# Causal attention with biases, output projection, layer norms and a block-quantised linear

A Trainium2 kernel in raw Bass, and a series of changes to it. Each change is traced through the code, then its result is given.

The kernel is written with one instruction stream per engine, and semaphores give all the order between engines. A first phase projects Q, K and V per batch, applies the rotary factors and stores the results in DRAM. The second phase runs 8 head groups of 4 batches: SP loads stacks into four rotating buffers, PE computes maxima two batches ahead, scores and PV products, ACT takes exponentials, and DVE finds the shifts and normalises into `attn`. The third phase runs 16 steps as a software pipeline through `iterations3`, in which PE, ACT, DVE and Pool work on different steps in one iteration: transpose, output projection, layer norm, block quantisation, linear, layer norm. Its weights and inputs are loaded by SP into bytes that the second phase has finished with, and a transposed quantised weight `wq_T` is prepared once.

## The inputs

The reference program's inputs, by name, type and shape:

~~~text
L0_attn_hidden_states: float32 [4, 1024, 512]
L0_attn_Wq: float32 [512, 512]
L0_attn_Wk: float32 [512, 512]
L0_attn_Wv: float32 [512, 512]
L0_attn_Wo: float32 [512, 512]
L0_attn_learnable_bias: float32 [32, 256]
L0_attn_softmax_offset: float32 [32]
L0_ffn_weight: float32 [512, 512]
L0_ffn_bias: float32 [512]
~~~

## The kernel

This version passes the check below. Parts that the changes do not touch are left out, as marked.

~~~python
from contextlib import ExitStack
import numpy as np
import concourse.bass as bass
from concourse import mybir
FP32 = mybir.dt.float32
FP32R = mybir.dt.float32r
BF16 = mybir.dt.bfloat16
I32 = mybir.dt.int32
ALU = mybir.AluOpType
ACT = mybir.ActivationFunctionType
AX = mybir.AxisListType
P = 128
B, S, DM = 4, 1024, 512
H, D = 32, 16
HALF = D // 2
BIAS = 256
HG = 4
G = H // HG
TOK = B * S
NK = DM // P
CH = 512
NCH = S // CH
NB = S // P
BAND = 3 * P
EXT = 512
PARTS = 3
STACK = 6 * D
ROWS = STACK + PARTS
VW = 2 * D
NEG = -1.0e30
LOWEST = -3.0e38
EPS = 1.0e-5
QBLK = 32
TINY = 2.0 ** -124
Q_PART = (0, 0, 0, 1, 1, 2)
K_DMAS = ((0, 3), (3, 2), (5, 1))
TILES = [(c, J) for c in range(NCH) for J in range(4 * (c + 1))]
NT = len(TILES)
NU = 2 * NT
T_OF_CHUNK = (4, NT)
def tile_cols(T):
    c, J = TILES[T]
    i0 = max(P * J, CH * c)
    return c, J, i0, CH * (c + 1) - i0
def band_cols(T):
    c, J, i0, w = tile_cols(T)
    b0 = i0 - P * J
    return b0, max(0, min(BAND - b0, w))
BANDED = [T for T in range(NT) if band_cols(T)[1]]
NBAND = len(BANDED)
def max_units():
    out = []
    for I in range(NB):
        end = P * (I + 1)
        if end <= CH:
            out.append((I, 0, end))
        else:
            cut = min(end - BAND, CH)
            out += [(I, 0, cut), (I, cut, end)]
    return out
MAX_UNITS = max_units()
NMU = len(MAX_UNITS)
NM = HG * NMU
AHEAD = 2
SPREAD = 22
def units_behind(u):
    return range(min(NM, NM * u // SPREAD), min(NM, NM * (u + 1) // SPREAD))
PV_LEFT, EVAC_LEFT, OT_LEFT = 1, 2, 5
EVAC_0, OT_0, MT = 10, 12, 23
MISC = {}
# ... lines 71 to 73 left out
    MISC[(_b, "O0")] = len(MISC)
    MISC[(_b, "M")] = len(MISC)
    if _b == B - 1:
        MISC[(_b, "O1")] = len(MISC)
NMISC = len(MISC)
def misc_before(g, b, kind, last):
    skipped = sum(last and (bb, "M") in MISC and MISC[(bb, "M")] < MISC[(b, kind)]
                  for bb in range(B - AHEAD, B))
    return g * NMISC + AHEAD + MISC[(b, kind)] - skipped
def ahead(g, b, k=AHEAD):
    return (g, b + k) if b + k < B else (g + 1, b + k - B)
def ring(base, k, depth):
    return base + max(k - depth + 1, 0)
FIRST = 1
W3 = 2
N3 = TOK // P // W3
LEAD = 4
class Step3:
    def __init__(self, pair, k):
        self.s, self.par, self.turn = 2 * pair + k, k % 2, pair + k // 2
        self.exists = not isinstance(self.s, int) or 0 <= self.s < N3
def iterations3(eng, body, weight=None):
    for i in range(-LEAD, 0):
        if weight and i == -1:
            weight()
        body(lambda j: Step3(0, i + j))
    with eng.Fori(0, (N3 - LEAD) // 2 - 1) as pair:
        for k in range(2):
            body(lambda j: Step3(pair, k + j))
    for i in range(N3 - LEAD - 2, N3):
        body(lambda j: Step3(0, i + j))
def build(nc, hT, h, wqT, wkT, wvT, woT, bias, bias_rev, offset, wff, bff, cos, sin, out):
    ctx = ExitStack()
    with ctx:
        def sb(name, shape, dt=FP32):
            return ctx.enter_context(nc.sbuf_tensor(name, shape, dt))
        def sem(name):
            return ctx.enter_context(nc.semaphore(name))
        def dram(name, shape, dt):
            return nc.dram_tensor(name, shape, dt).ap()
        q_parts = dram("q_parts", [PARTS, D, H, TOK], BF16)
        k_parts = dram("k_parts", [PARTS, D, H, TOK], BF16)
        v_dram = dram("v_dram", [TOK, H * VW], FP32)
        ext_dram = dram("ext_dram", [H, EXT], FP32)
        extk_dram = dram("extk_dram", [H, EXT], FP32)
        extr_dram = dram("extr_dram", [2, H, EXT], FP32)
        toep_q = dram("toep_q", [H, P, BAND], FP32)
        toep_k = dram("toep_k", [H, P, BAND], FP32)
        toep_r = dram("toep_r", [2, H, P, BAND], FP32)
        attn = sb("attn", [P, TOK // P, DM])
        q_stack = sb("q_stack", [P, 4, HG, S], BF16)
        k_stack = sb("k_stack", [P, 4, HG, S], BF16)
# ... lines 126 to 131 left out
        junk = sb("junk", [P, 2, BAND], BF16)
        work = sb("work", [P, 4, CH])
        ident = sb("ident", [P, P])
        ident16 = sb("ident16", [P, P], BF16)
        ident_r = sb("ident_r", [P, P], FP32R)
        ext_r = sb("ext_r", [H, 2, EXT], FP32R)
# ... lines 138 to 147 left out
        rden = sb("rden", [P, 2, 4, HG])
        ext_q = work[0:H, 0, :]
        ext_k = work[0:H, 1, :]
        ext_rest = work[0:H, 2:4, :]
        w_sb = attn[:, 0:12, :].rearrange("p (w k) n -> p w k n", w=3)
        hT_sb = attn[:, 12:20, :].rearrange("p (c k) t -> p c k t", c=2)
# ... lines 154 to 166 left out
        ps = ctx.enter_context(nc.psum_tensor("ps", [P, 8, CH], FP32))
# ... lines 168 to 173 left out
        def wide(i, half):
            return st3[i][:, half * W3 * DM:(half + 1) * W3 * DM].rearrange("p (w n) -> p w n", w=W3)
        wo_sb = st3[0].rearrange("p (k n) -> p k n", k=NK)
        wff_sb = st3[1].rearrange("p (k n) -> p k n", k=NK)
        h_in = [wide(2, 0), wide(2, 1)]
# ... lines 179 to 197 left out
        NQ = DM // QBLK
# ... lines 199 to 290 left out
        block = ctx.enter_context(nc.Block())
        def start_counters(eng, counters):
            for counter in counters:
                eng.sem_inc(counter, FIRST)
        def loop_and_peel(eng, n, body):
            with eng.Fori(0, n - 1) as i:
                body(i, False)
            body(n - 1, True)
        @block.sync
        def _(sp):
            start_counters(sp, parts_stored + v_stored + out_stored)
            def wait_then_address(signal, count):
                sp.wait_ge(signal, count)
                sp.sem_inc(sp_passed, 1)
            def load_hT(b, c):
                sp.dma_start(hT_sb[:, c, :, :],
                             hT.rearrange("(k p) t -> p k t", p=P)[:, :, bass.ds(b * S + c * CH, CH)])\
                    .then_inc(hT_loaded[c], 16)
# ... lines 309 to 325 left out
            def skew(vectors, at):
                return bass.AP(tensor=vectors.tensor, offset=at + P - 1, ap=[[EXT, H], [-1, P], [1, BAND]])
# ... lines 328 to 331 left out
            def phase1(b, last):
                for c in range(NCH):
# ... lines 334 to 344 left out
                    for t in range(4):
                        wait_then_address(v_ready, FIRST + b * 8 + c * 4 + t + 1)
                        sp.dma_start(
                            v_dram[bass.ds(b * S + c * CH + t * P, P), :].rearrange("p (h w) -> p h w", w=VW),
                            v_out[:, t % 2]).then_inc(v_stored[t % 2], 16)
                    if not last:
                        wait_then_address(proj_done, b * 24 + c * 12 + 12)
                        load_hT(b + 1, c)
            loop_and_peel(sp, B, phase1)
            for i in range(2):
                sp.wait_ge(parts_stored[i], FIRST + 16 * 6 * 16)
                sp.wait_ge(v_stored[i], FIRST + 16 * 16)
            sp.wait_ge(toep_stored, 16 * 4)
            def load_stack(g, b, buf):
                def rows(scr, s0, ns):
                    return scr[s0:s0 + ns, :, bass.ds(g * HG, HG), b * S:(b + 1) * S]\
                        .rearrange("s d h t -> (s d) h t")
                for r, s in enumerate(Q_PART):
                    sp.dma_start(q_stack[D * r:D * (r + 1), buf, :, :], rows(q_parts, s, 1))\
                        .then_inc(stack_loaded[buf], 16)
                for r, ns in K_DMAS:
                    sp.dma_start(k_stack[D * r:D * (r + ns), buf, :, :], rows(k_parts, 0, ns))\
                        .then_inc(stack_loaded[buf], 16)
            def load_v(g, b, buf):
                sp.dma_start(v_sb[:, buf, :, :],
                             v_dram[b * S:(b + 1) * S, bass.ds(g * HG * VW, HG * VW)]
                             .rearrange("(j p) w -> p j w", p=P)).then_inc(v_loaded[buf], 16)
            def load_bias_q(g, hl):
                sp.dma_start(bias_q[:, hl, :],
                             toep_q[bass.ds(g * HG + hl, 1), :, :].rearrange("a p c -> (a p) c"))\
                    .then_inc(bias_q_loaded[hl], 16)
            def load_bias_k(g, par):
                for s in range(2):
                    sp.dma_start(bias_r[:, bass.ds(par, 1), s, :, :].rearrange("p a h c -> p (a h) c").bitcast(FP32),
                                 toep_r[s, bass.ds(g * HG, 2), :, :].rearrange("h p c -> p h c"))\
                        .then_inc(bias_r_loaded, 16)
                sp.dma_start(bias_k[:, bass.ds(par, 1), :, :].rearrange("p a h c -> p (a h) c"),
                             toep_k[bass.ds(g * HG + 2, 2), :, :].rearrange("h p c -> p h c"))\
                    .then_inc(bias_k_loaded, 16)
            def load_shift(n, buf):
                wait_then_address(shift_split, n + 1)
                for s in range(PARTS):
                    sp.dma_start(q_stack[STACK + s:STACK + s + 1, buf, :, :]
                                 .rearrange("p h (i t) -> p (h i) t", t=P),
                                 shift_parts[:, s, :]).then_inc(shift_loaded[buf], 16)
# ... lines 390 to 399 left out
            def phase2(g, last):
                for b in range(B):
                    n = g * B + b
                    more = not (last and b >= B - AHEAD)
                    wait_then_address(scored, FIRST + n * NU)
                    if not (last and b >= 1):
                        gs, bs = ahead(g, b, 3)
                        load_stack(gs, bs, bs)
                    if b == 1 and not last:
                        load_bias_k(g + 1, (g + 1) % 2)
                    if not (last and b == B - 1):
                        wait_then_address(pv_done, FIRST + n * NT)
                        gv, bv = ahead(g, b, 1)
                        load_v(gv, bv, bv % 2)
                    if b == 1 and not last:
                        for hl in range(HG):
                            wait_then_address(max_read, (n + 2) * NM + (hl + 1) * NMU)
                            load_bias_q(g + 1, hl)
                    if more:
                        load_shift(n + 2, (b + 2) % B)
            loop_and_peel(sp, G, phase2)
            sp.wait_ge(scored, FIRST + 30 * NU)
            sp.dma_start(wo_sb, woT.rearrange("(k p) n -> p k n", p=P)).then_inc(wo_loaded, 16)
            sp.dma_start(wff_sb, wff.rearrange("(k p) n -> p k n", p=P)).then_inc(wff_loaded, 16)
            sp.wait_ge(max_read, 32 * NM)
            sp.dma_start(bff_sb, bff.partition_broadcast(P)).then_inc(bff_loaded, 16)
            def load_h(t):
                sp.dma_start(h_in[t.par],
                             h[bass.ds(t.s * W3 * P, W3 * P), :].rearrange("(w p) n -> p w n", p=P))\
                    .then_inc(h_loaded[t.par], 16)
            sp.wait_ge(scored, FIRST + 31 * NU)
            load_h(Step3(0, 0))
            load_h(Step3(0, 1))
            def iteration(at):
                if at(3).exists and at(5).exists:
                    wait_then_address(y_read, FIRST + at(3).s + 1)
                    load_h(at(5))
                t = at(0)
                if t.exists:
                    wait_then_address(out_ready, FIRST + W3 * t.s + W3)
                    sp.dma_start(out[bass.ds(t.s * W3 * P, W3 * P), :].rearrange("(w p) n -> p w n", p=P),
                                 res[t.par]).then_inc(out_stored[t.par], 16)
            iterations3(sp, iteration)
            for i in range(2):
                sp.wait_ge(out_stored[i], FIRST + 16 * N3 // 2)
        @block.tensor
        def _(pe):
            start_counters(pe, [scored, pv_done])
            def wait_bank(b, k):
                if k < 0:
                    pe.wait_ge(raw_ready, FIRST + b * 8)
                    pe.wait_ge(v_ready, FIRST + b * 8)
                elif k % 12 < 8:
                    pe.wait_ge(raw_ready, FIRST + b * 8 + k // 12 * 4 + k % 12 // 2 + 1)
                else:
                    pe.wait_ge(v_ready, FIRST + b * 8 + k // 12 * 4 + k % 12 - 8 + 1)
            def phase1(b, last):
                for c in range(NCH):
                    pe.wait_ge(hT_loaded[c], (b + 1) * 16)
                    for i in range(12):
# ... lines 460 to 462 left out
                        if i % 4 == 0:
                            pe.wait_ge(w_loaded[i // 4], 16)
                        for kt in range(NK):
                            if i < 8:
                                m = ((i % 4) % 2) * 2 + (i % 4) // 2
                                lhsT = w_sb[:, i // 4, kt, m * P:(m + 1) * P]
                                rhs = hT_sb[:, c, kt, :]
                            else:
                                lhsT = hT_sb[:, c, kt, (i - 8) * P:(i - 7) * P]
                                rhs = w_sb[:, 2, kt, :]
                            mm = pe.matmul(ps[:, bank, :], lhsT, rhs, start=(kt == 0), stop=(kt == NK - 1))
                        mm.then_inc(proj_done, 1)
            loop_and_peel(pe, B, phase1)
            wait_bank(B, -1)
            pe.wait_ge(ident_ready, 5)
            pe.wait_ge(ones_set, 4)
            def maxima(g, b, n, ks, first=False):
                for k in ks:
                    I, c0, c1 = MAX_UNITS[k % NMU]
                    hl = k // NMU
                    if k == 0:
                        pe.wait_ge(stack_loaded[b], 16 * 9 * (g + 1))
                    if not first or n * NM + k >= 2:
                        pe.wait_ge(max_read, n * NM + k - 1)
                    pe.matmul(ps_max[:, k % 2, 0:c1 - c0], q_stack[0:STACK, b, hl, I * P:(I + 1) * P],
                              k_stack[0:STACK, b, hl, c0:c1], start=True, stop=True).then_inc(max_scored, 1)
            def scores(g, b, n, u):
                c, J, i0, w = tile_cols(u // 2)
                if u == 0:
                    pe.wait_ge(shift_loaded[b], 16 * PARTS * (g + 1))
                    pe.wait_ge(bias_r_loaded, 16 * 2 * (g + 1))
                pe.wait_ge(exp_done, FIRST + ring(g * B * NU, b * NU + u, 2))
                b0, bw = band_cols(u // 2)
                on_pe = bw and u % 2 == 0
                for hh in range(2):
                    hl = 2 * (u % 2) + hh
                    mm = pe.matmul(ps_s[:, u % 2, hh, 0:w], k_stack[0:ROWS, b, hl, J * P:(J + 1) * P],
                                   q_stack[0:ROWS, b, hl, i0:i0 + w], start=True, stop=not on_pe)
                    if on_pe:
                        for s in range(2):
                            rhs = bias_r[:, bass.ds(g % 2, 1), s, hh, b0:b0 + bw].rearrange("p a c -> p (a c)")
                            mm = pe.matmul(ps_s[:, 0, hh, 0:bw], ident_r[:, :], rhs,
                                           start=False, stop=(s == 1))
                mm.then_inc(scored, 1)
            def pv(g, b, n, T):
                c, J, i0, w = tile_cols(T)
                pe.wait_ge(exp_done, FIRST + n * NU + 2 * T + 2)
                if T == 0:
                    pe.wait_ge(v_loaded[b % 2], 16 * (g * 2 + b // 2 + 1))
                if J == 0:
                    pe.wait_ge(o_copied, FIRST + n * 2 + c)
                for hl in range(HG):
                    mm = pe.matmul(ps_o[VW * hl:VW * (hl + 1), i0 - CH * c:CH],
                                   v_sb[:, b % 2, J, VW * hl:VW * (hl + 1)], probs[:, T % 3, hl, 0:w],
                                   start=(J == 0), stop=(T + 1 in T_OF_CHUNK))
                mm.then_inc(pv_done, 1)
            def transpose_out(g, b, n, c, last):
                pe.wait_ge(o_copied, FIRST + n * 2 + c + 1)
                pe.wait_ge(misc_read, misc_before(g, b, f"O{c}", last))
                for i in range(4):
                    mm = pe.transpose(ps_t[:, i * P:(i + 1) * P], o_sb[:, c, i * P:(i + 1) * P], ident[:, :])
                mm.then_inc(transposed, 1)
            def transpose_shift(n, before):
                pe.wait_ge(shift_steps, 4 * n + 2)
                if not isinstance(before, int) or before > 0:
                    pe.wait_ge(misc_read, before)
                pe.transpose(ps_t[0:HG * NB, 0:P], shift[:, :], ident[:, :]).then_inc(transposed, 1)
            for n in range(AHEAD):
                maxima(0, n, n, range(NM), True)
                transpose_shift(n, n)
            def phase2(g, last):
                for b in range(B):
                    n = g * B + b
                    ga, ba = ahead(g, b)
                    more = not (last and b >= B - AHEAD)
                    for u in range(NU):
                        scores(g, b, n, u)
                        if b and u == PV_LEFT:
                            pv(g, b - 1, n - 1, NT - 1)
                        if u % 2 and u > 1:
                            pv(g, b, n, u // 2 - 1)
                        if more:
                            maxima(ga, ba, n + 2, units_behind(u))
                        if b and u == OT_LEFT:
                            transpose_out(g, b - 1, n - 1, 1, last)
                        if u == OT_0:
                            transpose_out(g, b, n, 0, last)
                        if u == MT and more:
                            transpose_shift(n + 2, misc_before(g, b, "M", last))
                    if b == B - 1:
                        pv(g, b, n, NT - 1)
                        transpose_out(g, b, n, 1, last)
            loop_and_peel(pe, G, phase2)
            pe.wait_ge(exp_done, FIRST + 32 * NU)
            pe.wait_ge(misc_read, G * NMISC)
            pe.wait_ge(wo_loaded, 16)
            def transpose_weight():
                pe.wait_ge(wq_steps, 24)
                for kt in range(NK):
                    if kt:
                        pe.wait_ge(wq_copied, kt)
                    for nt in range(NK):
                        mm = pe.transpose(ps_w[:, nt * P:(nt + 1) * P], wq_nat[:, nt, kt * P:(kt + 1) * P],
                                          ident16[:, :])
                    mm.then_inc(wq_t, 1)
                pe.wait_ge(wq_copied, NK)
            def transpose_attn(s, par):
                pe.wait_ge(at_copied, s + 1)
                pe.wait_ge(at_evac, FIRST + s)
                for w in range(W3):
                    for kt in range(NK):
                        mm = pe.transpose(ps_at[:, w, kt * P:(kt + 1) * P],
                                          at_in[par][:, w, kt * P:(kt + 1) * P], ident[:, :])
                mm.then_inc(at_t, 1)
            def out_projection(s, par):
                pe.wait_ge(at_evac, FIRST + s + 1)
                pe.wait_ge(y_read, FIRST + s)
                for w in range(W3):
                    for kt in range(NK):
                        mm = pe.matmul(ps_y[:, w, :], at_T[par][:, w, kt * P:(kt + 1) * P], wo_sb[:, kt, :],
                                       start=(kt == 0), stop=(kt == NK - 1))
                mm.then_inc(y_done, 1)
            def transpose_quantised(s, par):
                pe.wait_ge(a_ready, FIRST + s + 1)
                pe.wait_ge(a_evac, FIRST + s)
                for w in range(W3):
                    for kt in range(NK):
                        mm = pe.transpose(ps_a[:, w, kt * P:(kt + 1) * P], aq[par][:, w, kt * P:(kt + 1) * P],
                                          ident16[:, :])
                mm.then_inc(a_t, 1)
            def linear(s, par):
                pe.wait_ge(a_evac, FIRST + s + 1)
                pe.wait_ge(z_read, FIRST + s)
                for w in range(W3):
                    for kt in range(NK):
                        mm = pe.matmul(ps_z[:, w, :], aq_T[par][:, w, kt * P:(kt + 1) * P], wq_T[:, kt, :],
                                       start=(kt == 0), stop=(kt == NK - 1))
                mm.then_inc(z_done, 1)
            def iteration(at):
                for work, t in ((transpose_attn, at(4)), (out_projection, at(4)),
                                (transpose_quantised, at(1)), (linear, at(1))):
                    if t.exists:
                        work(t.s, t.par)
            iterations3(pe, iteration, transpose_weight)
        @block.scalar
        def _(act):
            start_counters(act, [raw_ready, v_ready, exp_done, o_copied, at_evac, a_evac, out_ready])
            def phase1(b, last):
                for c in range(NCH):
                    for q in range(4):
                        pair = 4 * c + q
                        k = c * 12 + 2 * q
                        act.wait_ge(proj_done, b * 24 + k + 2)
                        act.wait_ge(raw_read_dve, FIRST + ring(b * 8, pair, 2))
                        act.wait_ge(sin_ready, FIRST + ring(b * 8, pair, 2))
                        act.activation(raw[:, q % 2, :, :], ps[:, k % 8:k % 8 + 2, :], ACT.Copy,
                                       scale=float(D) ** -0.5 if q < 2 else 1.0).then_inc(raw_ready, 1)
                        act.wait_ge(rot_ready, FIRST + b * 8 * 2 + 2 * pair + 2)
                        act.wait_ge(parts_stored[q % 2], FIRST + b * 4 * 96 + (pair // 2) * 96)
                        act.activation(part_bufs[q % 2][:, 0, :, :], rot[:, q % 2, :, :], ACT.Copy)\
                            .then_inc(rot_hi, 1)
                        act.wait_ge(rest_ready, b * 8 + pair + 1)
                        act.activation(part_bufs[q % 2][:, 1, :, :], rest, ACT.Copy).then_inc(rot_mid, 1)
                    for t in range(4):
                        k = c * 12 + 8 + t
# ... lines 628 to 630 left out
                        act.activation(v_out[:, t % 2, :, 0:D],
                                       ps[:, k % 8, :].rearrange("p (h d) -> p h d", d=D), ACT.Copy)\
                            .then_inc(v_ready, 1)
            act.wait_ge(ones_set, 3)
            loop_and_peel(act, B, phase1)
            act.wait_ge(rot_lo, 32)
            def exp_unit(g, b, n, u):
                c, J, i0, w = tile_cols(u // 2)
                if u % 2 and u // 2 in BANDED:
                    act.wait_ge(biased, n * NBAND + BANDED.index(u // 2) + 1)
                else:
                    act.wait_ge(scored, FIRST + n * NU + u + 1)
                act.wait_ge(pv_done, FIRST + ring(g * B * NT, b * NT + u // 2, 3))
                pr = u % 2
                act.activation(probs[:, (u // 2) % 3, 2 * pr:2 * pr + 2, 0:w], ps_s[:, pr, :, 0:w],
                               ACT.Exp).then_inc(exp_done, 1)
            def copy_out(n, c, done):
                act.wait_ge(pv_done, FIRST + n * NT + done)
                act.activation(o_sb[:, c, :], ps_o, ACT.Copy).then_inc(o_copied, 1)
            def exp_off(n, b):
                act.wait_ge(off_shift_ready, n + 1)
                act.activation(e_off[:, b, :], off_shift[:, b % 2, :], ACT.Exp).then_inc(e_off_ready, 1)
            for n in range(AHEAD):
                exp_off(n, n)
            def phase2(g, last):
                for b in range(B):
                    n = g * B + b
                    for u in range(NU):
                        exp_unit(g, b, n, u)
                        if b and u == EVAC_LEFT:
                            copy_out(n - 1, 1, NT)
                        if u == EVAC_0:
                            copy_out(n, 0, T_OF_CHUNK[0])
                    if not (last and b >= B - AHEAD):
                        exp_off(n + 2, (b + 2) % B)
                    if b == B - 1:
                        copy_out(n, 1, NT)
            loop_and_peel(act, G, phase2)
            def copy_weight_T():
                for kt in range(NK):
                    act.wait_ge(wq_t, kt + 1)
                    act.activation(wq_T[:, kt, :], ps_w[:, 0:DM], ACT.Copy).then_inc(wq_copied, 1)
            def copy_attn_T(s, par):
                act.wait_ge(at_t, s + 1)
                act.activation(at_T[par], ps_at, ACT.Copy).then_inc(at_evac, 1)
            def copy_quantised_T(s, par):
                act.wait_ge(a_t, s + 1)
                act.activation(aq_T[par], ps_a, ACT.Copy).then_inc(a_evac, 1)
            def root(which, s, par, stats_done, done):
                act.wait_ge(stats_done, s * 6 + 4)
                act.activation(std[:, which, par, :], mv[:, which, par, :, 1], ACT.Sqrt,
                               bias=eps[:, :]).then_inc(done, 1)
            def normalise(which, s, par, stats_done, dst, src, done):
                act.wait_ge(stats_done, s * 6 + 6)
                for w in range(W3):
                    act.activation(dst[:, w, :], src[:, w, :], ACT.Identity,
                                   bias=nmr[:, which, par, w:w + 1], scale=rstd[:, which, par, w:w + 1])\
                        .then_inc(done, 1)
            def normalise1(s, par):
                if not isinstance(s, int) or s > 1:
                    act.wait_ge(x2b_ready, s - 1)
                normalise(0, s, par, ln1_steps, x2[par], yv[par], x2_ready)
            def normalise2(s, par, turn):
                act.wait_ge(out_stored[par], FIRST + turn * 16)
                normalise(1, s, par, ln2_steps, res[par], zv, out_ready)
            def iteration(at):
                if at(4).exists:
                    copy_attn_T(at(4).s, at(4).par)
                t = at(3)
                if t.exists:
                    root(0, t.s, t.par, ln1_steps, std1)
                    normalise1(t.s, t.par)
                if at(1).exists:
                    copy_quantised_T(at(1).s, at(1).par)
                t = at(0)
                if t.exists:
                    root(1, t.s, t.par, ln2_steps, std2)
                    normalise2(t.s, t.par, t.turn)
            iterations3(act, iteration, copy_weight_T)
        @block.gpsimd
        def _(pool):
            start_counters(pool, [sin_ready, a_ready])
            pool.memset(ext_q[:, 0:P], 0.0).then_inc(ext_zeroed, 1)
            pool.memset(ext_q[:, P + BIAS:EXT], NEG).then_inc(ext_zeroed, 1)
            pool.memset(ext_k[:, 0:P - 1], NEG).then_inc(ext_zeroed, 1)
            pool.memset(ext_k[:, P - 1 + BIAS:EXT], 0.0).then_inc(ext_zeroed, 1)
            pool.memset(ident[:, :], 0.0).then_inc(ident_set, 1)
            pool.wait_ge(ident_set, 1)
            pool.affine_select(out=ident[:, :], in_=ident[:, :], compare_op=ALU.not_equal, fill=1.0,
                               base=0, pattern=[[-1, P]], channel_multiplier=1).then_inc(ident_ready, 1)
            pool.wait_ge(ident_ready, 1)
            pool.tensor_copy(ident16[:, :], ident[:, :]).then_inc(ident_ready, 1)
            pool.wait_ge(ident_ready, 2)
            pool.memset(k_stack[STACK:ROWS, 0:3, :, :], 1.0).then_inc(ones_set, 1)
            pool.wait_ge(ones_set, 1)
            for r in range(2):
                pool.memset(v_out[:, r, :, D:VW], 1.0).then_inc(ones_set, 1)
            pool.memset(mx[:, :, :, :, :], LOWEST).then_inc(ident_ready, 1)
            pool.memset(eps[:, :], EPS).then_inc(ident_ready, 1)
            pool.wait_ge(ext_loaded, 32)
# ... lines 731 to 738 left out
            def phase1(b, last):
                for c in range(NCH):
                    for q in range(4):
                        pair = 4 * c + q
                        pool.wait_ge(raw_ready, FIRST + b * 8 + pair + 1)
                        pool.wait_ge(rot_ready, FIRST + b * 16 + 2 * max(pair - 1, 0))
                        pool.tensor_tensor(by_sin[:, q % 2, :, :], raw[:, q % 2, :, :],
                                           rope_cs[:, 1, q % 2, c:c + 1, :].broadcast_to([P, 2, CH]),
                                           ALU.mult).then_inc(sin_ready, 1)
            loop_and_peel(pool, B, phase1)
            pool.wait_ge(rot_lo, 32)
            for i in range(2):
# ... lines 751 to 754 left out
            pool.wait_ge(misc_read, G * NMISC)
            pool.wait_ge(scored, FIRST + 32 * NU)
            pool.wait_ge(pv_done, FIRST + 32 * NT)
            def copy_attn(s, par):
                pool.tensor_copy(at_in[par], attn[:, bass.ds(s * W3, W3), :]).then_inc(at_copied, 1)
            def scale_q(s, par):
                pool.wait_ge(x2_ready, 2 * (s + 1))
                pool.wait_ge(q_steps, s * 5 + 5)
                pool.tensor_tensor(qs[par].rearrange("p w (q e) -> p (w q) e", e=QBLK),
                                   x2[par].rearrange("p w (q e) -> p (w q) e", e=QBLK),
                                   qinv[:, par * 2 * NQ:(par + 1) * 2 * NQ].unsqueeze(2)
                                   .broadcast_to([P, 2 * NQ, QBLK]), ALU.mult).then_inc(q_scaled, 1)
                pool.tensor_tensor(x2b[par], x2[par], bff_sb.unsqueeze(1).broadcast_to([P, W3, DM]),
                                   ALU.add).then_inc(x2b_ready, 1)
            def unscale_q(s, par):
                pool.wait_ge(round_steps, s * 5 + 5)
                pool.tensor_tensor(aq[par].rearrange("p w (q e) -> p (w q) e", e=QBLK),
                                   rounded.rearrange("p w (q e) -> p (w q) e", e=QBLK),
                                   qscale[:, par * 2 * NQ:(par + 1) * 2 * NQ].unsqueeze(2)
                                   .broadcast_to([P, 2 * NQ, QBLK]), ALU.mult).then_inc(a_ready, 1)
            pool.wait_ge(bff_loaded, 16)
            copy_attn(0, 0)
            def iteration(at):
                t = at(1)
                if t.exists:
                    unscale_q(t.s, t.par)
                t = at(5)
                if t.exists:
                    if not isinstance(t.s, int) or t.s > 1:
                        pool.wait_ge(at_t, t.s - 1)
                    copy_attn(t.s, t.par)
                t = at(2)
                if t.exists:
                    scale_q(t.s, t.par)
            iterations3(pool, iteration)
        @block.vector
        def _(dve):
# ... lines 792 to 816 left out
            dve.wait_ge(off_loaded, 16)
            dve.tensor_scalar(neg_off[:, :], off[:, :], -1.0, None, ALU.mult).then_inc(neg_off_ready, 1)
            dve.wait_ge(neg_off_ready, 1)
            dve.wait_ge(ident_ready, 4)
# ... lines 821 to 823 left out
            def max_unit(g, n, k, par):
# ... lines 825 to 828 left out
                slot = 1 if c0 == 0 else 2
                dve.wait_ge(max_scored, n * NM + k + 1)
                if k % NMU == 0:
                    dve.wait_ge(bias_q_loaded[hl], 16 * (g + 1))
# ... lines 833 to 836 left out
                if c1 > band0:
# ... lines 838 to 841 left out
                    ins = dve.tensor_tensor_reduce(
                        out=junk[:, k % 2, 0:c1 - lo], in0=ps_max[:, k % 2, lo - c0:c1 - c0],
                        in1=bias_q[:, hl, t0:BAND], scale=1.0, scalar=LOWEST, op0=ALU.add, op1=ALU.max,
                        accum_out=mx[:, par, hl, I, 0:1])
                ins.then_inc(max_read, 1)
            def add_bias(g, n, T):
                b0, bw = band_cols(T)
                if T == 0:
                    dve.wait_ge(bias_k_loaded, 16 * (g + 1))
                dve.wait_ge(scored, FIRST + n * NU + 2 * T + 2)
                tile = ps_s[:, 1, :, 0:bw]
                dve.tensor_tensor(tile, tile, bias_k[:, bass.ds(g % 2, 1), :, b0:b0 + bw]
                                  .rearrange("p a h c -> p (a h) c"), ALU.add).then_inc(biased, 1)
            def shifts(g, n, par, before):
                dve.wait_ge(max_read, (n + 1) * NM)
                dve.tensor_reduce(neg_max[:, :], mx[:, par].rearrange("p h i s -> p (h i) s"),
                                  AX.X, ALU.max, negate=True).then_inc(shift_steps, 1)
                dve.wait_ge(shift_steps, 4 * n + 1)
                def by_head(t):
                    return t.rearrange("p (h i) -> p h i", h=HG)
                def heads(t):
                    return t[:, bass.ds(g * HG, HG)].unsqueeze(2).broadcast_to([P, HG, NB])
# ... lines 864 to 878 left out
            def normalise(g, b, n, c, last):
                before = misc_before(g, b, f"O{c}", last)
                f = n * 2 + c
                dve.wait_ge(transposed, before + 1)
                dve.wait_ge(e_off_ready, n + 1)
                o = ps_t.rearrange("p (i h w) -> p i h w", i=4, h=HG)
                dve.tensor_tensor(den[:, c], o[:, :, :, D],
                                  e_off[:, b, :].rearrange("p (h i) -> p i h", h=HG)[:, c * 4:(c + 1) * 4, :],
                                  ALU.add).then_inc(den_steps, 1)
                dve.wait_ge(den_steps, f * 2 + 1)
                dve.reciprocal(rden[:, c], den[:, c]).then_inc(den_steps, 1)
                dve.wait_ge(den_steps, f * 2 + 2)
                dst = attn[:, b * NB + c * 4:b * NB + c * 4 + 4, bass.ds(g * HG * D, HG * D)]
                dve.tensor_tensor(dst.rearrange("p i (h d) -> p i h d", h=HG), o[:, :, :, 0:D],
                                  rden[:, c].unsqueeze(3).broadcast_to([P, 4, HG, D]),
                                  ALU.mult).then_inc(misc_read, 1)
# ... lines 895 to 922 left out
            MASK = 0x7F800000
            ROUND = 1.5 * 2.0 ** 22
            def by_block(t):
                return t.rearrange("p w (q e) -> p (w q) e", e=QBLK)
            def per_block(t, par):
                return t[:, par * W3 * NQ:(par + 1) * W3 * NQ]
            def spread(t, par):
                return per_block(t, par).unsqueeze(2).broadcast_to([P, W3 * NQ, QBLK])
            def scales(x, par, steps, base):
# ... lines 932 to 937 left out
                dve.tensor_scalar(per_block(pow2, par).bitcast(I32), per_block(scale4, par).bitcast(I32),
                                  MASK, None, ALU.bitwise_and).then_inc(steps, 1)
                dve.wait_ge(steps, base + 3)
                dve.tensor_scalar(per_block(qscale, par), per_block(pow2, par), 0.25, None, ALU.mult)\
# ... lines 942 to 944 left out
            def round_fp4(q, steps, base):
# ... lines 946 to 949 left out
                dve.wait_ge(steps, base + 2)
                dve.tensor_scalar(mant, mant, 1.0, None, ALU.max).then_inc(steps, 1)
                dve.wait_ge(steps, base + 3)
                dve.scalar_tensor_tensor(clip, mant, ROUND, clip, ALU.mult, ALU.add).then_inc(steps, 1)
                dve.wait_ge(steps, base + 4)
                dve.scalar_tensor_tensor(rounded, mant, -ROUND, clip, ALU.mult, ALU.add).then_inc(steps, 1)
            dve.wait_ge(wff_loaded, 16)
            dve.wait_ge(scored, FIRST + 32 * NU)
            dve.wait_ge(pv_done, FIRST + 32 * NT)
            for i in range(2):
                x = wff_sb[:, 2 * i:2 * i + 2, :]
                base = 12 * i
                scales(x, i, wq_steps, base)
                dve.wait_ge(wq_steps, base + 5)
                dve.tensor_tensor(by_block(qs[i]), by_block(x), spread(qinv, i), ALU.mult).then_inc(wq_steps, 1)
                dve.wait_ge(wq_steps, base + 6)
                round_fp4(qs[i], wq_steps, base + 6)
                dve.wait_ge(wq_steps, base + 11)
                dve.tensor_tensor(by_block(wq_nat[:, 2 * i:2 * i + 2, :]), by_block(rounded),
                                  spread(qscale, i), ALU.mult).then_inc(wq_steps, 1)
                dve.wait_ge(wq_steps, base + 12)
            def moments(which, x, par, steps, s):
                for w in range(W3):
                    dve.bn_stats(stats[:, which, w, :], x[:, w, :]).then_inc(steps, 1)
                dve.wait_ge(steps, s * 6 + 2)
                dve.sem_inc(dve_passed, 1)
                for w in range(W3):
                    dve.bn_aggr(mv[:, which, par, w, :], stats[:, which, w, :]).then_inc(steps, 1)
            def factors(which, par, steps, std_ready, s):
                dve.wait_ge(std_ready, s + 1)
                dve.reciprocal(rstd[:, which, par, :], std[:, which, par, :]).then_inc(steps, 1)
                dve.wait_ge(steps, s * 6 + 5)
                dve.scalar_tensor_tensor(nmr[:, which, par, :], mv[:, which, par, :, 0], -1.0,
                                         rstd[:, which, par, :], ALU.mult, ALU.mult).then_inc(steps, 1)
            def residual1(s, par, half):
                dve.wait_ge(y_done, s + 1)
                dve.wait_ge(h_loaded[par], 16 * (half + 1))
                dve.tensor_tensor(yv[par], ps_y, h_in[par], ALU.add).then_inc(y_read, 1)
                dve.wait_ge(y_read, FIRST + s + 1)
                moments(0, yv[par], par, ln1_steps, s)
            def residual2(s, par):
                dve.wait_ge(z_done, s + 1)
                dve.wait_ge(x2b_ready, s + 1)
                dve.wait_ge(out_ready, FIRST + 2 * s)
                dve.tensor_tensor(zv, ps_z, x2b[par], ALU.add).then_inc(z_read, 1)
                dve.wait_ge(z_read, FIRST + s + 1)
                moments(1, zv, par, ln2_steps, s)
            def block_scales(s, par):
                dve.wait_ge(x2_ready, 2 * (s + 1))
                scales(x2[par], par, q_steps, s * 5)
            def round_scaled(s, par):
                dve.wait_ge(q_scaled, s + 1)
                dve.wait_ge(a_ready, FIRST + s)
                round_fp4(qs[par], round_steps, s * 5)
            def iteration(at):
                t = at(3)
                if t.exists:
                    residual1(t.s, t.par, t.turn)
                if at(1).exists:
                    round_scaled(at(1).s, at(1).par)
                if t.exists:
                    factors(0, t.par, ln1_steps, std1, t.s)
                if at(0).exists:
                    residual2(at(0).s, at(0).par)
                if at(2).exists:
                    block_scales(at(2).s, at(2).par)
                if at(0).exists:
                    factors(1, at(0).par, ln2_steps, std2, at(0).s)
            iterations3(dve, iteration)
def rope_tables():
    inv = np.float32(1.0) / np.float32(10000.0) ** (np.arange(HALF, dtype=np.float32) / np.float32(HALF))
    ang = (np.arange(S, dtype=np.float32)[None, :] * inv[:, None].astype(np.float32)).astype(np.float32)
    out = []
    for f in (np.cos, np.sin):
        t = f(ang).astype(np.float32)
        t = np.repeat(t, H, axis=0).reshape(2, P, S).transpose(1, 0, 2)
        out.append(np.ascontiguousarray(t))
    return out
def kernel(**inputs):
# ... lines 1029 to 1031 left out
    def by_dim(w):
        return w.reshape(H, D, DM).transpose(2, 1, 0).reshape(DM, DM)
# ... lines 1034 to 1044 left out
    args = {k: nc.dram_tensor(k, list(v.shape), FP32, kind="ExternalInput").ap() for k, v in arrays.items()}
    out = nc.dram_tensor("out", [TOK, DM], FP32, kind="ExternalOutput").ap()
# ... lines 1047 to 1050 left out
~~~

## The check

Each version is built for the chip and then run in the instruction-level simulator with its race detector on. The run must end, and the outputs must be finite and agree with the reference within bounds. A version can fail by a data race (a PSUM bank conflict among them), a semaphore race, a deadlock, NaN or inf, wrong values, a read of memory that it has not written, or a refusal by the build. The simulator fills memory that was never written with NaN and refuses most reads of bytes that still belong to an earlier tile.

## Change 1, to the kernel above

~~~diff
--- before.py
+++ after.py
@@ -427,7 +427,6 @@
                 sp.dma_start(h_in[t.par],
                              h[bass.ds(t.s * W3 * P, W3 * P), :].rearrange("(w p) n -> p w n", p=P))\
                     .then_inc(h_loaded[t.par], 16)
-            sp.wait_ge(scored, FIRST + 31 * NU)
             load_h(Step3(0, 0))
             load_h(Step3(0, 1))
             def iteration(at):
~~~

The change removes SP's wait for `scored` to reach `FIRST + 31 * NU` before the first two `load_h` calls. Two things are to be checked: whether the waits SP has already passed in `phase2` order every PE read of the bytes under `h_in` before those loads, and whether every earlier DMA write into those bytes has landed before `load_h` writes them.

`scored` starts at `FIRST` = 1, gains one per score unit and is never lowered. With `NU` = 24 the removed line asks for 1 + 31 * 24 = 745. `loop_and_peel(sp, G, phase2)` ends with `phase2(7, True)`, and its pass b = 3 has n = 31, so `wait_then_address(scored, FIRST + n * NU)` asks for the same 745 on the same queue. At 745 PE has finished the scores of batches 0 to 30. The Trainium skill's page "TensorE: Matmul & The Clock Gate" states that matmuls complete in program order, so every earlier PE read is over too. The removed line could never block, whichever bytes `st3[2]` covers.

In pass b = 3 the tests on `last and b >= 1`, `last and b == B - 1` and `more` let no load through, so every `phase2` load was issued before that wait. Before scoring batch 30, PE waits for `stack_loaded[2]` at 16 * 9 * 8 = 1152 and `shift_loaded[2]` at 16 * 3 * 8 = 384. The count 745 therefore proves those writes landed, and `load_h` follows them.

Verdict: it passes the check.

Result: the version passed the check.

## Change 2, on top of change 1

~~~diff
--- before.py
+++ after.py
@@ -92,10 +92,8 @@
     def __init__(self, pair, k):
         self.s, self.par, self.turn = 2 * pair + k, k % 2, pair + k // 2
         self.exists = not isinstance(self.s, int) or 0 <= self.s < N3
-def iterations3(eng, body, weight=None):
+def iterations3(eng, body):
     for i in range(-LEAD, 0):
-        if weight and i == -1:
-            weight()
         body(lambda j: Step3(0, i + j))
     with eng.Fori(0, (N3 - LEAD) // 2 - 1) as pair:
         for k in range(2):
@@ -554,17 +552,16 @@
             loop_and_peel(pe, G, phase2)
             pe.wait_ge(exp_done, FIRST + 32 * NU)
             pe.wait_ge(misc_read, G * NMISC)
+            for kt in range(NK):
+                pe.wait_ge(wq_steps, 24)
+                if kt:
+                    pe.wait_ge(wq_copied, kt)
+                for nt in range(NK):
+                    mm = pe.transpose(ps_w[:, nt * P:(nt + 1) * P], wq_nat[:, nt, kt * P:(kt + 1) * P],
+                                      ident16[:, :])
+                mm.then_inc(wq_t, 1)
             pe.wait_ge(wo_loaded, 16)
-            def transpose_weight():
-                pe.wait_ge(wq_steps, 24)
-                for kt in range(NK):
-                    if kt:
-                        pe.wait_ge(wq_copied, kt)
-                    for nt in range(NK):
-                        mm = pe.transpose(ps_w[:, nt * P:(nt + 1) * P], wq_nat[:, nt, kt * P:(kt + 1) * P],
-                                          ident16[:, :])
-                    mm.then_inc(wq_t, 1)
-                pe.wait_ge(wq_copied, NK)
+            pe.wait_ge(wq_copied, NK)
             def transpose_attn(s, par):
                 pe.wait_ge(at_copied, s + 1)
                 pe.wait_ge(at_evac, FIRST + s)
@@ -598,11 +595,11 @@
                                        start=(kt == 0), stop=(kt == NK - 1))
                 mm.then_inc(z_done, 1)
             def iteration(at):
-                for work, t in ((transpose_attn, at(4)), (out_projection, at(4)),
-                                (transpose_quantised, at(1)), (linear, at(1))):
+                for work, t in ((transpose_attn, at(4)), (transpose_quantised, at(1)),
+                                (out_projection, at(4)), (linear, at(1))):
                     if t.exists:
                         work(t.s, t.par)
-            iterations3(pe, iteration, transpose_weight)
+            iterations3(pe, iteration)
         @block.scalar
         def _(act):
             start_counters(act, [raw_ready, v_ready, exp_done, o_copied, at_evac, a_evac, out_ready])
@@ -665,10 +662,9 @@
                     if b == B - 1:
                         copy_out(n, 1, NT)
             loop_and_peel(act, G, phase2)
-            def copy_weight_T():
-                for kt in range(NK):
-                    act.wait_ge(wq_t, kt + 1)
-                    act.activation(wq_T[:, kt, :], ps_w[:, 0:DM], ACT.Copy).then_inc(wq_copied, 1)
+            for kt in range(NK):
+                act.wait_ge(wq_t, kt + 1)
+                act.activation(wq_T[:, kt, :], ps_w[:, 0:DM], ACT.Copy).then_inc(wq_copied, 1)
             def copy_attn_T(s, par):
                 act.wait_ge(at_t, s + 1)
                 act.activation(at_T[par], ps_at, ACT.Copy).then_inc(at_evac, 1)
@@ -693,11 +689,12 @@
                 act.wait_ge(out_stored[par], FIRST + turn * 16)
                 normalise(1, s, par, ln2_steps, res[par], zv, out_ready)
             def iteration(at):
-                if at(4).exists:
-                    copy_attn_T(at(4).s, at(4).par)
                 t = at(3)
                 if t.exists:
                     root(0, t.s, t.par, ln1_steps, std1)
+                if at(4).exists:
+                    copy_attn_T(at(4).s, at(4).par)
+                if t.exists:
                     normalise1(t.s, t.par)
                 if at(1).exists:
                     copy_quantised_T(at(1).s, at(1).par)
@@ -705,7 +702,7 @@
                 if t.exists:
                     root(1, t.s, t.par, ln2_steps, std2)
                     normalise2(t.s, t.par, t.turn)
-            iterations3(act, iteration, copy_weight_T)
+            iterations3(act, iteration)
         @block.gpsimd
         def _(pool):
             start_counters(pool, [sin_ready, a_ready])
~~~

The change moves the weight transposes and copies ahead of the output-stage iterations and reorders PE's and ACT's steps inside each iteration. Two things are to be checked: whether the new orders of `transpose_quantised`, `out_projection`, `root` and `copy_attn_T` leave no cycle of waits with DVE and Pool, and whether `ps_w` and `wq_T` are free and ordered by `wq_t` and `wq_copied` at their new place.

In iteration i, DVE opens with `residual1` for step i + 3, whose `y_done` PE gave in iteration i - 1; this releases ACT's `root`. PE's `transpose_attn` for step i + 4 needs only `at_copied` and `at_evac` from iteration i - 1. `round_scaled` for step i + 1 uses Pool's `scale_q` of iteration i - 1, and `unscale_q` opens Pool's iteration, so `transpose_quantised` gets `a_ready`. `copy_attn_T`, behind `root`, releases `out_projection`. `factors` follows `std1` and releases `normalise1`; then `copy_quantised_T` and `residual2` of step i release `linear`. Each of these waits points to an earlier iteration or to work named before it here, so no circle closes.

Before the weight loop PE passes `exp_done` at `FIRST + 32 * NU` and the final `misc_read`. Its calls for batch 31 also waited for the last `o_copied` and, through `shift_steps`, for every `max_read`. No earlier reader of `ps` remains. `wq_steps` at 24 puts DVE's earlier work behind too. `wq_t` at kt + 1 precedes each ACT copy, so the writes of `wq_T` follow all of this; `wq_copied` at kt precedes each rewrite of `ps_w`, and `wq_copied` at 4 every iteration, hence `linear`'s reads of `wq_T`.

Verdict: it passes the check.

Result: the version passed the check.

## Change 3, to the kernel above

~~~diff
--- before.py
+++ after.py
@@ -418,10 +418,10 @@
                     if more:
                         load_shift(n + 2, (b + 2) % B)
             loop_and_peel(sp, G, phase2)
-            sp.wait_ge(scored, FIRST + 30 * NU)
+            sp.wait_ge(scored, FIRST + 32 * NU)
+            sp.wait_ge(pv_done, FIRST + 32 * NT)
             sp.dma_start(wo_sb, woT.rearrange("(k p) n -> p k n", p=P)).then_inc(wo_loaded, 16)
             sp.dma_start(wff_sb, wff.rearrange("(k p) n -> p k n", p=P)).then_inc(wff_loaded, 16)
-            sp.wait_ge(max_read, 32 * NM)
             sp.dma_start(bff_sb, bff.partition_broadcast(P)).then_inc(bff_loaded, 16)
             def load_h(t):
                 sp.dma_start(h_in[t.par],
~~~

The change makes SP wait for all of `scored` and `pv_done` before loading `wo_sb` and `wff_sb`, and drops its `max_read` wait before `bff_sb`. Two things are to be checked: whether DVE's last `max_unit` accesses to the bytes under `bff_sb` are ordered before its load without that wait, and whether `scored` and `pv_done` reach their final counts without anything SP issues afterwards.

`NM` = 48, so the dropped wait asked `max_read` for 32 * 48 = 1536. DVE's `shifts` for batch 31 opens with `dve.wait_ge(max_read, (n + 1) * NM)`, the same 1536, before it raises `shift_steps` for that batch. PE's `transpose_shift` for batch 31 waits for `shift_steps` at 4 * 31 + 2 = 126. PE meets that call at `u == MT and more` in batch 29, ahead of the scores of batches 30 and 31. `scored` at `FIRST + 32 * NU` = 769 therefore implies 126 steps, and these imply 1536 reads. The `bff_sb` load stays behind the last `max_unit`.

For batches 30 and 31 PE uses the stacks, shifts, `v_sb` and bias tiles that SP issued inside `phase2`. ACT needs `scored`, `biased` and `pv_done`. PE's wait on `wo_loaded` follows its whole `phase2`, including the final `pv(g, b, n, NT - 1)`. After DVE's `wff_loaded` wait every call at that level is printed, and none is `add_bias`, so those calls come earlier. Pool asks for `bff_loaded` after `scored`. Both counts, 769 and 1 + 32 * 12 = 385, arrive without a later load.

Verdict: it passes the check.

Result: the version passed the check.

## Change 4, to the kernel above

~~~diff
--- before.py
+++ after.py
@@ -598,12 +598,19 @@
                         mm = pe.matmul(ps_z[:, w, :], aq_T[par][:, w, kt * P:(kt + 1) * P], wq_T[:, kt, :],
                                        start=(kt == 0), stop=(kt == NK - 1))
                 mm.then_inc(z_done, 1)
-            def iteration(at):
-                for work, t in ((transpose_attn, at(4)), (out_projection, at(4)),
-                                (transpose_quantised, at(1)), (linear, at(1))):
-                    if t.exists:
-                        work(t.s, t.par)
-            iterations3(pe, iteration, transpose_weight)
+            for s in range(2):
+                transpose_attn(s, s)
+                out_projection(s, s)
+            def phase3(s2, last):
+                for par in range(2):
+                    s = s2 * 2 + par
+                    transpose_quantised(s, par)
+                    if not last:
+                        transpose_attn(s + 2, par)
+                    linear(s, par)
+                    if not last:
+                        out_projection(s + 2, par)
+            loop_and_peel(pe, N3 // 2, phase3)
         @block.scalar
         def _(act):
             start_counters(act, [raw_ready, v_ready, exp_done, o_copied, at_evac, a_evac, out_ready])
~~~

The change replaces PE's `iterations3` call, which took `transpose_weight`, with a two-step prologue and a peeled `phase3` loop running `transpose_attn` and `out_projection` two steps ahead. Two things are to be checked: whether `wq_t` still receives the increments that `copy_weight_T` waits for, and whether PE's new order is free of a cycle with ACT's order of `copy_attn_T`, `root` and `copy_quantised_T`.

`wq_t` is raised only in `transpose_weight`, and no line of the new PE code calls it, so its total is 0. ACT still passes `copy_weight_T`, which `iterations3` calls at i = -1 and which waits first for `wq_t` at 1. That wait cannot be met, but ACT has to finish i = -2 before it gets there.

PE's prologue transposes steps 0 and 1, so `at_t` is 2. `phase3` then opens with `transpose_quantised` for step 0, waiting for `a_ready` at `FIRST + 1` = 2, and `transpose_attn(s + 2, par)` stands behind it. ACT's i = -2 opens with `copy_attn_T` for step 2, waiting for `at_t` at 3; `root` for step 1 is behind. DVE's i = -2 stops in `factors` for step 1, waiting for `std1` at 2; `block_scales` for step 0 is behind. Pool stops in `scale_q` for step 0, waiting for `q_steps` at 5 from those `block_scales`. `unscale_q` for step 0, which would raise `a_ready` to 2, is behind that on Pool. The circle PE, ACT, DVE, Pool, PE is closed.

Verdict: it deadlocks.

Result: the version deadlocked.

~~~text
DeadlockException: Deadlock detected!
simulate(): machine quiescent with 26 timeline(s) still parked — deadlock:
  core 0 I-4419: parked on SemWait { wait: SyncWait { sync_type: semaphore, id: 184, ant_name: Some("a_ready"), wait_mode: sem_ge_reg, wait_value: None, wait_reg: Some("PE_tmp_4415") }, receive_overhead_ns: 12 }
  core 0 I-5824: parked on SemWait { wait: SyncWait { sync_type: semaphore, id: 172, ant_name: Some("at_t"), wait_mode: sem_ge_imm, wait_value: Some(3), wait_reg: None }, receive_overhead_ns: 8 }
  core 0 I-5826: parked on DeviceAcquire { device: Engine { engine: Activation, component: WAIT_STAGE }, role: OTHER, parts: DeviceParts { mask: 65535, mode: 0 } }
  core 0 I-5828: parked on DeviceAcquire { device: Engine { engine: Activation, component: WAIT_STAGE }, role: OTHER, parts: DeviceParts { mask: 65535, mode: 0 } }
[cut]
~~~
